# Flamingo gated cross-attention layer with fp8-rounded feed-forward and gated residuals

A Trainium2 kernel in raw Bass, and a series of changes to it. Each change is traced through the code, then its result is given.

The kernel runs three stages, each in its own `nc.Block()`: weight and mask preparation, K/V/Q projections per batch, and attention with the feed-forward part over `NQ` chunks of four heads. Every operand of the projections is split into a high and a low part, and TensorE sums three products per 128-channel block in PSUM banks that VectorE evacuates into four `stage` slots. In the attention stage TensorE computes scores once for the row maxima and once for ScalarE's `Exp`, while VectorE, Pool and SP handle maxima, denominators, normalisation and DMA traffic. Each engine runs its own instruction stream. Within a stage, explicit semaphores with running totals order the hand-overs of a buffer, and slot numbers k in `period` place the work of neighbouring chunks side by side.

## The inputs

The reference program's inputs, by name, type and shape:

~~~text
x: float32 [8, 512, 1024]
ctx_2048: float32 [8, 512, 1024]
mask_Bx1x2048_fk1: float32 [8, 1, 1024]
g_xattn: float32 [1]
g_ffn: float32 [1]
L0_xattn_Wq: float32 [512, 512]
L0_xattn_bq: float32 [512]
L0_xattn_Wk: float32 [512, 512]
L0_xattn_bk: float32 [512]
L0_xattn_Wv: float32 [512, 512]
L0_xattn_bv: float32 [512]
L0_ffn_input2: float32 [1024, 1024]
L0_ffn_scale: float32 []
L0_ffn_scale1: float32 []
~~~

## The kernel

This version passes the check below. Parts that the changes do not touch are left out, as marked.

~~~python
from contextlib import ExitStack
import concourse.bass as bass
from concourse import mybir
ALU = mybir.AluOpType
ACT = mybir.ActivationFunctionType
AX = mybir.AxisListType.X
F32 = mybir.dt.float32
F32R = mybir.dt.float32r
BF16 = mybir.dt.bfloat16
U32 = mybir.dt.uint32
P = 128
HALF = 512
EPS = 1e-5
NEG_Q, NEG_K = 8000.0, 125.0
EXPONENT_BITS = 0x7F800000
F8_MIN_NORMAL = 2.0 ** -6
ROUND_TO_4_BITS = 1.5 * 2.0 ** 20
F8_OVERFLOW = 2.0 ** 120 / 1.8
def wait(eng, sem, value):
    if isinstance(value, int) and value <= 0:
        return
    eng.wait_ge(sem, value)
def flamingo_gated_layer(nc, x, ctx, mask, g_xattn, g_ffn, Wq, bq, Wk, bk, Wv, bv, W2, scale, scale1, out):
    B, C, T = x.shape
    S = ctx.shape[2]
    HEADS, D = 16, C // 16
    CB = C // P
    QH = P // D
    QUADS = C // P
    NQ = B * QUADS
    SJ = S // P
    TH = T // HALF
    TC = HALF // P
    KC = T // P
    INV_SQRT_D = 1.0 / float(D) ** 0.5
    assert (C, T, S, D, TH) == (512, 1024, 1024, 32, 2)
    x_rows = x.rearrange("b c t -> (b c) t")
    out_rows = out.rearrange("b c t -> (b c) t")
    q_scr = nc.dram_tensor("q_scr", [B * C, T], F32, kind="Internal").ap()
    k_scr = nc.dram_tensor("k_scr", [B * C, S], F32, kind="Internal").ap()
    v_scr = nc.dram_tensor("v_scr", [NQ, S, P], F32, kind="Internal").ap()
    inv_scr = nc.dram_tensor("inv_scr", [TH, QH, HALF], F32, kind="Internal").ap()
    qx_scr = nc.dram_tensor("qx_scr", [2, B, QUADS, T], F32, kind="Internal").ap()
    kx_scr = nc.dram_tensor("kx_scr", [2, B, QUADS, S], F32, kind="Internal").ap()
    tm_scr = nc.dram_tensor("tm_scr", [B, QUADS, T], F32, kind="Internal").ap()
    ctxs = ExitStack()
    with ctxs:
        def sem(name, stack=ctxs):
            return stack.enter_context(nc.semaphore(name))
        def sb(name, shape, dt, stack=ctxs):
            return stack.enter_context(nc.sbuf_tensor(name, shape, dt))
        def pb(name, shape, dt, stack=ctxs):
            return stack.enter_context(nc.psum_tensor(name, shape, dt))
# ... lines 54 to 62 left out
        F8_STEPS = 6
        def f8_step(step, y, big, q, isnan):
            if step == 0:
                return nc.vector.tensor_scalar(big.bitcast(U32), y.bitcast(U32), EXPONENT_BITS, None, ALU.bitwise_and)
# ... lines 67 to 75 left out
        with ExitStack() as st:
# ... lines 77 to 84 left out
            with ExitStack() as su:
# ... lines 86 to 106 left out
                with nc.Block() as block:
                    @block.sync
                    def _(sp):
                        for n, w in enumerate((Wk, Wv, Wq)):
                            sp.dma_start(w_nat[:, n], w.rearrange("(a p) c -> p a c", p=P)).then_inc(w_loaded[n], 16)
                        sp.dma_start(m_nat[:, :], mask.rearrange("b o (j p) -> (b o j) p", p=P)).then_inc(mask_loaded, 16)
                        sp.dma_start(m_rows[:, :], mask.rearrange("b o t -> (b o) t")).then_inc(mask_loaded, 16)
                        wait(sp, extra_done, 3)
                        for r in range(2):
                            for q in range(QUADS):
                                sp.dma_start(qx_scr[r, :, q, :], qx[:, r, :].bitcast(F32)).then_inc(stored, 16)
                                sp.dma_start(kx_scr[r, :, q, :], kx[:, r, :].bitcast(F32)).then_inc(stored, 16)
                        for q in range(QUADS):
                            sp.dma_start(tm_scr[:, q, :], m_rows[:, :]).then_inc(stored, 16)
                        wait(sp, stored, 16 * 5 * QUADS)
                    @block.gpsimd
                    def _(pool):
                        pool.memset(ident_f[:, :], 0.0).then_inc(ident_done, 1)
                        wait(pool, ident_done, 1)
                        pool.affine_select(out=ident_f[:, :], in_=ident_f[:, :], compare_op=ALU.not_equal, fill=1.0,
                                           base=0, pattern=[[-1, P]], channel_multiplier=1).then_inc(ident_done, 1)
                        pool.memset(ones[:, :], 1.0).then_inc(ident_done, 1)
                        pool.memset(neg_half[:, :], -0.5).then_inc(ident_done, 1)
                    @block.scalar
                    def _(act):
                        act.dma_start(bias_k[:, :], bk.rearrange("(a p) -> p a", p=P), allow_slow_non_contiguous=True).then_inc(bias_loaded, 16)
                        act.dma_start(bias_q[:, :], bq.rearrange("(a p) -> p a", p=P), allow_slow_non_contiguous=True).then_inc(bias_loaded, 16)
                        act.dma_start(bias_v[:, :], bv.partition_broadcast(P)).then_inc(bias_loaded, 16)
                        for n, g in enumerate((g_xattn, g_ffn, scale, scale1)):
                            act.dma_start(gl[:, n:n + 1], g.partition_broadcast(P)).then_inc(gates_loaded, 16)
                        wait(act, gates_loaded, 64)
                        act.activation(gt[:, 0:2], gl[:, 0:2], ACT.Tanh).then_inc(tanh_done, 1)
                        for n, w in enumerate(w_names):
                            for cb in range(CB):
                                i = n * CB + cb
                                wait(act, w_turned, i + 1)
                                act.activation(w_hi[w][:, cb], bank[i % 6][:, :], ACT.Copy).then_inc(hi_done, 1)
                        wait(act, bias_loaded, 48)
                    @block.tensor
                    def _(pe):
                        wait(pe, ident_done, 2)
                        for n in range(3):
                            wait(pe, w_loaded[n], 16)
                            for cb in range(CB):
                                i = n * CB + cb
                                wait(pe, lo_done, i - 5)
                                for ob in range(CB):
                                    last = nc.tensor.transpose(bank[i % 6][:, ob * P:(ob + 1) * P],
                                                               w_nat[:, n, ob, cb * P:(cb + 1) * P], ident_f[:, :])
                                last.then_inc(w_turned, 1)
                        wait(pe, mask_loaded, 32)
                        nc.tensor.transpose(bank[7][:, 0:B * SJ], m_nat[:, :], ident_f[0:B * SJ, 0:B * SJ]).then_inc(m_turned, 1)
                    @block.vector
                    def _(dve):
                        n_chain = [0]
                        def chain(ins):
                            n_chain[0] += 1
                            ins.then_inc(chain_done, 1)
                            wait(dve, chain_done, n_chain[0])
                        wait(dve, ident_done, 2)
                        chain(nc.vector.tensor_copy(ident_r[:, :], ident_f[:, :]))
                        chain(nc.vector.tensor_copy(ident_b[:, :], ident_f[:, :]))
                        for n, w in enumerate(w_names):
                            for cb in range(CB):
                                i = n * CB + cb
                                wait(dve, hi_done, i + 1)
                                nc.vector.tensor_tensor(w_lo[w][:, cb], bank[i % 6][:, :], w_hi[w][:, cb].bitcast(F32),
                                                        ALU.subtract).then_inc(lo_done, 1)
                        wait(dve, m_turned, 1)
                        chain(nc.vector.tensor_copy(sm_cols[:, :], bank[7][:, 0:B * SJ]))
                        chain(nc.vector.tensor_scalar(qx[:, 0, :], m_rows[:, :], -NEG_Q, None, ALU.mult))
                        nc.vector.tensor_scalar(qx[:, 1, :], m_rows[:, :], 1.0, NEG_Q, ALU.subtract, ALU.mult).then_inc(extra_done, 1)
                        nc.vector.tensor_scalar(kx[:, 0, :], m_rows[:, :], 1.0, -NEG_K, ALU.subtract, ALU.mult).then_inc(extra_done, 1)
                        nc.vector.tensor_scalar(kx[:, 1, :], m_rows[:, :], 0.0, NEG_K, ALU.mult, ALU.add).then_inc(extra_done, 1)
                        wait(dve, tanh_done, 1)
                        chain(nc.vector.tensor_copy(g1[:, :], gt[:, 0:1]))
                        chain(nc.vector.tensor_copy(scl[:, :], gl[:, 2:3]))
                        chain(nc.vector.tensor_copy(scl1[:, :], gl[:, 3:4]))
                        chain(nc.vector.reciprocal(gt[:, 2:4], gl[:, 2:4]))
                        chain(nc.vector.tensor_tensor(gt[:, 2:3], gt[:, 2:3], gt[:, 3:4], ALU.mult))
                        chain(nc.vector.tensor_tensor(g2[:, :], gt[:, 1:2], gt[:, 2:3], ALU.mult))
            with ExitStack() as pr:
# ... lines 189 to 210 left out
                STG = 4
# ... lines 212 to 220 left out
                stats_done = sem("stats_done", pr)
                ve_done = sem("ve_done", pr)
                rstd_done = sem("rstd_done", pr)
                sm_set = sem("sm_set", pr)
                mbs_done = sem("mbs_done", pr)
                group_done = sem("group_done", pr)
                bank_free = sem("bank_free", pr)
                v_masked = sem("v_masked", pr)
                stage_stored = [sem(f"stage_stored{i}", pr) for i in range(STG)]
                NB = len(bank)
                GK = CB * 2
                GV = SJ
                G = 2 * GK + GV
                with nc.Block() as block:
                    @block.gpsimd
                    def _(pool):
                        with pool.Fori(0, B) as b:
                            wait(pool, ve_done, b + 1)
                            nc.gpsimd.tensor_tensor(rstd[:, :], ve[:, :], neg_half[:, :], ALU.pow).then_inc(rstd_done, 1)
                    @block.sync
                    def _(sp):
                        with sp.Fori(0, B) as b:
                            wait(sp, bank_free, NB + b * G)
                            sp.dma_start(m_b[:, :], mask[b, 0, :].partition_broadcast(P)).then_inc(m_loaded, 16)
                            for g in range(G):
                                src = stage[:, g % STG]
                                if GK <= g < GK + GV:
                                    j = g - GK
                                    wait(sp, v_masked, b * GV + j + 1)
                                    dst = v_scr[bass.ds(b * QUADS, QUADS), j * P:(j + 1) * P, :].rearrange("q s d -> s q d")
                                    src = src.rearrange("p (q d) -> p q d", q=QUADS)
                                else:
                                    wait(sp, bank_free, b * G + g + 1 + NB)
                                    to, gg = (k_scr, g) if g < GK else (q_scr, g - GK - GV)
                                    dst = to[bass.ds(b * C + (gg // 2) * P, P), (gg % 2) * HALF:(gg % 2 + 1) * HALF]
                                sp.dma_start(dst, src).then_inc(stage_stored[g % STG], 16)
                        for i in range(STG):
                            wait(sp, stage_stored[i], 16 * B * (G // STG))
                    @block.scalar
                    def _(act):
                        def load_ctx(b):
                            wait(act, clo_done, b * CB)
                            for cb in range(CB):
                                act.dma_start(c_raw[:, cb], ctx[b, cb * P:(cb + 1) * P, :]).then_inc(c_loaded[cb], 16)
                        def load_x(b):
                            wait(act, xlo_done, b * CB)
                            for cb in range(CB):
                                act.dma_start(x_raw[:, cb], x[b, cb * P:(cb + 1) * P, :]).then_inc(x_loaded[cb], 16)
                        def load_w2(b):
                            wait(act, w2_done, b)
                            act.dma_start(w2f[:, :, :], W2[bass.ds(b * (W2B * P), W2B * P), :].rearrange("(a p) n -> p a n", p=P)).then_inc(w2_loaded, 16)
                        def split_ctx(b):
                            wait(act, group_done, b * G - GK)
                            for cb in range(CB):
                                wait(act, c_loaded[cb], 16 * (b + 1))
                                nc.scalar.activation(c_hi[:, cb], c_raw[:, cb], ACT.Copy).then_inc(chi_done, 1)
                        def batch(b, more):
                            if more:
                                load_ctx(b + 1)
                            wait(act, group_done, b * G)
                            for cb in range(CB):
                                wait(act, xn_done, b * CB + cb + 1)
                                nc.scalar.activation(x_hi[:, cb], xn[:, cb], ACT.Copy).then_inc(xhi_done, 1)
                            for g in range(GK, GK + GV):
                                j = g - GK
                                wait(act, bank_free, b * G + g + 1 + NB)
                                nc.scalar.activation(stage[:, g % STG], stage[:, g % STG], ACT.Copy,
                                                     scale=sm_now[:, j:j + 1]).then_inc(v_masked, 1)
                            if more:
                                load_x(b + 1)
                                load_w2(b + 1)
                                split_ctx(b + 1)
                        load_ctx(0)
                        load_x(0)
                        load_w2(0)
                        split_ctx(0)
                        with act.Fori(0, B - 1) as b:
                            batch(b, True)
                        batch(B - 1, False)
                    @block.tensor
                    def _(pe):
                        with pe.Fori(0, B) as b:
                            for g in range(G):
                                ready, hi, lo = (clo_done, c_hi, c_lo) if g < GK + GV else (xlo_done, x_hi, x_lo)
                                wait(pe, bank_free, b * G + g + 1)
                                acc = bank[g % NB][:, :]
                                for cb in range(CB):
                                    if g in (0, GK + GV):
                                        wait(pe, ready, b * CB + cb + 1)
                                    if GK <= g < GK + GV:
                                        j = g - GK
                                        s = slice(j * P, (j + 1) * P)
                                        pairs = ((hi[:, cb, s], w_hi["v"][:, cb]), (lo[:, cb, s], w_hi["v"][:, cb]),
                                                 (hi[:, cb, s], w_lo["v"][:, cb]))
                                    else:
                                        w, gg = ("k", g) if g < GK else ("q", g - GK - GV)
                                        o = slice((gg // 2) * P, (gg // 2 + 1) * P)
                                        s = slice((gg % 2) * HALF, (gg % 2 + 1) * HALF)
                                        pairs = ((w_hi[w][:, cb, o], hi[:, cb, s]), (w_lo[w][:, cb, o], hi[:, cb, s]),
                                                 (w_hi[w][:, cb, o], lo[:, cb, s]))
                                    for n, (a, m) in enumerate(pairs):
                                        last = nc.tensor.matmul(acc, a, m, start=(cb == 0 and n == 0),
                                                                stop=(cb == CB - 1 and n == 2))
                                last.then_inc(group_done, 1)
                    @block.vector
                    def _(dve):
                        def low_ctx(b):
                            for cb in range(CB):
                                wait(dve, chi_done, b * CB + cb + 1)
                                nc.vector.tensor_tensor(c_lo[:, cb], c_raw[:, cb], c_hi[:, cb].bitcast(F32),
                                                        ALU.subtract).then_inc(clo_done, 1)
                        def evacuate(b, g):
                            wait(dve, group_done, b * G + g + 1)
                            wait(dve, stage_stored[g % STG], 16 * (b * (G // STG) + g // STG))
                            acc, to = bank[g % NB][:, :], stage[:, g % STG]
                            if GK <= g < GK + GV:
                                nc.vector.tensor_tensor(to, acc, bias_v[:, :], ALU.add).then_inc(bank_free, 1)
                            else:
                                bias, m, gg = (bias_k, m_b, g) if g < GK else (bias_q, m_bs, g - GK - GV)
                                s = slice((gg % 2) * HALF, (gg % 2 + 1) * HALF)
                                nc.vector.scalar_tensor_tensor(to, acc, bias[:, gg // 2:gg // 2 + 1], m[:, s],
                                                               ALU.add, ALU.mult).then_inc(bank_free, 1)
                        def round_w2(b):
                            wait(dve, w2_loaded, 16 * (b + 1))
                            for a in range(W2B):
                                wf = w2f[:, a]
                                q = w2q[:, bass.ds(b * W2B + a, 1), :].rearrange("p a n -> p (a n)")
                                done = (b * W2B + a) * (F8_STEPS + 1)
                                nc.vector.tensor_scalar(wf, wf, scl1[:, 0:1], None, ALU.mult).then_inc(w2_chain, 1)
                                for step in range(F8_STEPS):
                                    wait(dve, w2_chain, done + step + 1)
                                    f8_step(step, wf, w2big[:, :], q, w2nan[:, :]).then_inc(w2_chain, 1)
                                wait(dve, w2_chain, done + F8_STEPS + 1)
                            nc.vector.memset(credit[:, :], 0.0).then_inc(w2_done, 1)
                        def batch(b, more):
                            for cb in range(CB):
                                wait(dve, x_loaded[cb], 16 * (b + 1))
                                for h in range(2):
                                    nc.vector.bn_stats(stats[:, cb, h], x_raw[:, cb, h * HALF:(h + 1) * HALF]).then_inc(stats_done, 1)
                            wait(dve, v_masked, b * GV)
                            wait(dve, stats_done, 3 * CB * b + 2 * CB)
                            nc.vector.tensor_copy(sm_now[:, :], sm_cols[:, bass.ds(b * SJ, SJ)]).then_inc(sm_set, 1)
                            for cb in range(CB):
                                nc.vector.bn_aggr(mv[:, cb], stats[:, cb]).then_inc(stats_done, 1)
                            wait(dve, stats_done, 3 * CB * (b + 1))
                            nc.vector.tensor_scalar(ve[:, :], mv[:, :, 1], EPS, None, ALU.add).then_inc(ve_done, 1)
                            wait(dve, rstd_done, b + 1)
                            for cb in range(CB):
                                nc.vector.tensor_scalar(xn[:, cb], x_raw[:, cb], mv[:, cb, 0:1], rstd[:, cb:cb + 1],
                                                        ALU.subtract, ALU.mult).then_inc(xn_done, 1)
                            wait(dve, m_loaded, 16 * (b + 1))
                            wait(dve, bank_free, NB + b * G)
                            nc.vector.tensor_scalar(m_bs[:, :], m_b[:, :], INV_SQRT_D, None, ALU.mult).then_inc(mbs_done, 1)
                            for g in range(GK // 2):
                                evacuate(b, g)
                            for cb in range(CB):
                                wait(dve, xhi_done, b * CB + cb + 1)
                                nc.vector.tensor_tensor(x_lo[:, cb], xn[:, cb], x_hi[:, cb].bitcast(F32),
                                                        ALU.subtract).then_inc(xlo_done, 1)
                            for g in range(GK // 2, GK + GV // 2):
                                evacuate(b, g)
                            round_w2(b)
                            for g in range(GK + GV // 2, GK + GV):
                                evacuate(b, g)
                            if more:
                                low_ctx(b + 1)
                            wait(dve, mbs_done, b + 1)
                            for g in range(GK + GV, G):
                                evacuate(b, g)
                        nc.vector.memset(credit[:, :], 0.0).then_inc(bank_free, NB)
                        low_ctx(0)
                        with dve.Fori(0, B - 1) as b:
                            batch(b, True)
                        batch(B - 1, False)
        with ExitStack() as at:
            NSLOT = 2 * SJ * QH
            KX, KS = 98, 100
            PR = 4
            XLEAD = 24
            k_st = [sb(f"k_st{i}", [P, QH, S], F32R, at) for i in range(2)]
# ... lines 401 to 413 left out
            max_rows = sb("max_rows", [2 * QH * TC, P], F32R, at)
            o_raw = sb("o_raw", [P, TH, HALF], F32, at)
            den = sb("den", [P, HALF], F32, at)
            den_c = sb("den_c", [P, HALF // 32], F32, at)
            inv_c = sb("inv_c", [P, HALF // 32], F32, at)
            tm_c = sb("tm_c", [P, TH, HALF // 32], F32, at)
            inv_b = sb("inv_b", [P, TH, HALF], F32, at)
            res = [sb(f"res{i}", [P, T], F32, at) for i in range(2)]
            y = sb("y", [P, T], F32, at)
            big = sb("big", [P, T], F32, at)
            y8 = sb("y8", [P, T], BF16, at)
            isnan = sb("isnan", [P, T], BF16, at)
            y8_t = sb("y8_t", [P, KC, P], BF16, at)
# ... lines 427 to 470 left out
            STACK_DMAS = 8 * QH
            NORM_STEPS = 14
            def real(n):
                return not isinstance(n, int) or 0 <= n < NQ
            def maxima_at(n, k):
                return (n + 1, 1, k - XLEAD) if k >= XLEAD else (n, 0, k + NSLOT - XLEAD)
            def tile_of_max(i):
                return i // 32, i % 32 // 8, i % 8 // 2, i % 2
            def run(eng, period):
                for n in range(-2, 2):
                    period(n, n % 2)
                with eng.Fori(1, NQ // 2 - 1) as i:
                    period(2 * i, 0)
                    period(2 * i + 1, 1)
                for n in range(NQ - 2, NQ + 2):
                    period(n, n % 2)
            with nc.Block() as block:
                @block.tensor
                def _(pe):
                    def scores(n, p, k):
                        th, j, h = k // 32, k % 32 // QH, k % QH
                        if j == 0 and h == 0:
                            wait(pe, max_set, 32 * (2 * n + th + 1))
                        wait(pe, exp_done, NSLOT * n + k - 1)
                        nc.tensor.matmul(s_bank[k % 2][:, :], k_st[p][0:KS, h, j * P:(j + 1) * P],
                                         q_st[p][0:KS, th, h, :], start=True, stop=True).then_inc(scores_ready, 1)
                    def scores_for_max(m, p, i):
                        th, h, tc, sh = tile_of_max(i)
                        if i == 0:
                            wait(pe, stacked, 16 * STACK_DMAS * (m + 1))
                        wait(pe, max_done, NSLOT * m + i - 1)
                        nc.tensor.matmul(x_bank[i % 2][:, :], q_st[p][0:KX, th, h, tc * P:(tc + 1) * P],
                                         k_st[p][0:KX, h, sh * HALF:(sh + 1) * HALF],
                                         start=True, stop=True).then_inc(x_ready, 1)
                    def times_v(m, p, c):
                        th, j = c // SJ, c % SJ
                        if c == 0:
                            wait(pe, v_loaded, 16 * (m + 1))
                        if j == 0:
                            wait(pe, o_copied, 2 * m + th)
# ... lines 511 to 573 left out
                def _(act):
                    def exp(n, k):
                        c, h = k // QH, k % QH
                        if h == 0:
                            wait(act, pv_done, 2 * SJ * n + c - PR + 1)
                            wait(act, pair_done, SJ * n + c // 2 - PR // 2 + 1)
                        wait(act, scores_ready, NSLOT * n + k + 1)
                        nc.scalar.activation(probs[:, c % PR, h, :], s_bank[k % 2][:, :], ACT.Exp).then_inc(exp_done, 1)
                    def copy_o(m, th):
                        wait(act, pv_done, 2 * SJ * m + SJ * (th + 1))
                        wait(act, norm_done, NORM_STEPS * (m - 1) + 1)
                        nc.scalar.activation(o_raw[:, th], o_bank[:, :], ACT.Copy).then_inc(o_copied, 1)
                    def copy_den(m, th):
                        wait(act, den_done, SJ * m + 4 * (th + 1))
                        wait(act, den_moved, 16 * QH * (2 * m + th))
                        nc.scalar.activation(den[:, :], d_bank[:, :], ACT.Copy).then_inc(den_copied, 1)
                    def copy_max(m, th):
                        wait(act, max_turned, 2 * m + th + 1)
                        wait(act, max_set, 32 * (2 * m + th))
                        nc.scalar.activation(max_rows[:, :], m_bank[0:2 * QH * TC, 0:P], ACT.Copy).then_inc(max_copied, 1)
                    def copy_y8(m):
                        wait(act, y8_turned, m + 1)
                        wait(act, ffn_done, 2 * m)
                        nc.scalar.activation(y8_t[:, :, :].rearrange("p k m -> p (k m)"), f_bank_b, ACT.Copy).then_inc(y8_copied, 1)
                    def split_hi(m, what):
                        if what == 0:
                            wait(act, raw_loaded, 32 * (m + 1))
                            wait(act, stacked, 16 * STACK_DMAS * m)
                        hi, raw = ((k_hi, k_raw), (q_hi, q_raw))[what]
                        nc.scalar.activation(hi[:, :], raw[:, :], ACT.Copy).then_inc(hi_done, 1)
                    def period(n, p):
                        for k in range(NSLOT):
                            if real(n):
                                exp(n, k)
                            if k == 5 and real(n - 1):
                                copy_o(n - 1, 1)
                            if k == 12 and real(n - 1):
                                copy_den(n - 1, 1)
                            if k == 28 and real(n):
                                copy_max(n, 1)
                            if k == 37 and real(n):
                                copy_o(n, 0)
                            if k == 44 and real(n):
                                copy_den(n, 0)
                            if k in (47, 50) and real(n + 2):
                                split_hi(n + 2, (k - 47) // 3)
                            if k == 55 and real(n - 1):
                                copy_y8(n - 1)
                            if k == 60 and real(n + 1):
                                copy_max(n + 1, 0)
                    run(act, period)
                @block.vector
                def _(dve):
# ... lines 627 to 634 left out
                    def negate_max(m, th):
# ... lines 636 to 641 left out
                        R = QH * TC
                        nc.vector.tensor_scalar(neg_max[:, 0:R], row_max[:, :], -1.0, None, ALU.mult).then_inc(negmax_done, 1)
                        wait(dve, negmax_done, done + 2)
                        nc.vector.scalar_tensor_tensor(neg_max[:, R:2 * R], row_max[:, :], -1.0, neg_max[:, 0:R].bitcast(F32),
                                                       ALU.mult, ALU.subtract).then_inc(negmax_done, 1)
                    def invert(m, th):
                        done = 2 * (2 * m + th)
                        wait(dve, den_moved, 16 * QH * (2 * m + th + 1))
                        wait(dve, inv_moved, 16 * (2 * m + th))
                        nc.vector.reciprocal(inv_c[:, :], den_c[:, :]).then_inc(inv_done, 1)
                        wait(dve, inv_done, done + 1)
                        wait(dve, tm_loaded, 16 * QH * (m + 1))
                        nc.vector.scalar_tensor_tensor(inv_c[:, :], inv_c[:, :], g1[:, 0:1], tm_c[:, th], ALU.mult,
                                                       ALU.mult).then_inc(inv_done, 1)
                    def norm(m, p, step):
                        x1 = res[p]
                        if step != 4:
                            wait(dve, norm_done, NORM_STEPS * m + step)
                        if step == 0:
                            wait(dve, o_copied, 2 * (m + 1))
                            wait(dve, inv_spread, 16 * QH * 2 * (m + 1))
                            ins = nc.vector.tensor_tensor(y[:, :], o_raw[:, :, :].rearrange("p a t -> p (a t)"),
                                                          inv_b[:, :, :].rearrange("p a t -> p (a t)"), ALU.mult)
                        elif step == 1:
                            wait(dve, res_loaded, 16 * (m + 1))
                            ins = nc.vector.tensor_tensor(x1[:, :], x1[:, :], y[:, :], ALU.add)
                        elif step in (2, 3):
                            ins = nc.vector.bn_stats(st2[:, step - 2], x1[:, (step - 2) * HALF:(step - 1) * HALF])
                        elif step == 4:
                            ins = nc.vector.bn_aggr(mv2[:, :], st2[:, :, :])
                        elif step == 5:
                            wait(dve, rs2_done, m)
                            ins = nc.vector.tensor_scalar(ve2[:, :], mv2[:, 1:2], EPS, None, ALU.add)
                        elif step == 6:
                            wait(dve, rs2_done, m + 1)
                            ins = nc.vector.tensor_tensor(rss[:, :], rs2[:, :], scl[:, :], ALU.mult)
                        elif step == 7:
                            ins = nc.vector.tensor_scalar(y[:, :], x1[:, :], mv2[:, 0:1], rss[:, 0:1], ALU.subtract, ALU.mult)
                        else:
                            if step == 11:
                                wait(dve, y8_turned, m)
                            ins = f8_step(step - 8, y[:, :], big[:, :], y8[:, :], isnan[:, :])
                        ins.then_inc(norm_done, 1)
                    def add_ffn(m, p, half):
                        s = slice(half * HALF, (half + 1) * HALF)
                        wait(dve, ffn_done, 2 * m + half + 1)
                        nc.vector.scalar_tensor_tensor(res[p][:, s], f_bank[:, :], g2[:, 0:1], res[p][:, s], ALU.mult,
                                                       ALU.add).then_inc(ffn_added, 1)
                    NORM_AT = {28: 0, 31: 1, 33: 2, 34: 3, 35: 4, 36: 5, 40: 6, 41: 7, 43: 8, 44: 9, 46: 10, 48: 11,
                               50: 12, 51: 13}
                    def period(n, p):
                        for k in range(NSLOT):
                            m, odd, i = maxima_at(n, k)
                            if NORM_AT.get(k) == 4 and real(n - 1):
                                wait(dve, norm_done, NORM_STEPS * (n - 1) + 4)
                            if real(m):
                                maximum(m, i)
                            if k == 11 and real(n - 2):
                                add_ffn(n - 2, p, 0)
                            if k == 16 and real(n - 1):
                                invert(n - 1, 1)
# ... lines 703 to 714 left out
                def _(pool):
                    def add_pair(n, r):
                        wait(pool, exp_done, NSLOT * n + 2 * QH * (r + 1))
                        wait(pool, den_done, SJ * n + r - 1)
                        a = 2 * r % PR
                        nc.gpsimd.tensor_tensor(pair_sum[:, r % 2], probs[:, a], probs[:, a + 1], ALU.add).then_inc(pair_done, 1)
                    def split_lo(m, what):
                        wait(pool, hi_done, 2 * m + what + 1)
                        hi, lo, raw = ((k_hi, k_lo, k_raw), (q_hi, q_lo, q_raw))[what]
                        nc.gpsimd.tensor_tensor(lo[:, :], raw[:, :], hi[:, :].bitcast(F32), ALU.subtract).then_inc(lo_done, 1)
                    def period(n, p):
                        for r in range(SJ):
                            if real(n):
                                add_pair(n, r)
                            if r == 3 and real(n - 1):
                                wait(pool, norm_done, NORM_STEPS * (n - 1) + 6)
                                nc.gpsimd.tensor_tensor(rs2[:, :], ve2[:, :], neg_half[:, 0:1], ALU.pow).then_inc(rs2_done, 1)
                            if r in (5, 6) and real(n + 2):
                                split_lo(n + 2, r - 5)
                    for i in range(2):
                        nc.gpsimd.memset(k_st[i][96:P, :, :].bitcast(F32), 1.0).then_inc(init_done, 1)
                        wait(pool, init_done, i + 1)
                    nc.gpsimd.memset(neg_max[:, :].bitcast(F32), 0.0).then_inc(init_done, 1)
                    run(pool, period)
                @block.sync
                def _(sp):
                    qx_q = qx_scr.rearrange("r b q t -> r (b q) t")
                    kx_q = kx_scr.rearrange("r b q t -> r (b q) t")
                    tm_q = tm_scr.rearrange("b q t -> (b q) t")
                    def stack(m, p):
# ... lines 745 to 748 left out
                        for h in range(QH):
                            rows = slice(D * h, D * (h + 1))
                            for at, part in ((0, k_hi), (32, k_hi), (64, k_lo)):
                                sp.dma_start(k_st[p][at:at + D, h, :].bitcast(F32), part[rows, :].bitcast(F32)).then_inc(stacked, 16)
                            sp.dma_start(k_st[p][96:98, h, :].bitcast(F32), kx_q[:, bass.ds(m, 1), :].rearrange("r o t -> r (o t)")).then_inc(stacked, 16)
                            for at, part in ((0, q_hi), (32, q_lo), (64, q_hi)):
                                sp.dma_start(q_st[p][at:at + D, :, h, :].bitcast(F32), part[rows, :].bitcast(F32).rearrange("d (a t) -> d a t", a=TH)).then_inc(stacked, 16)
                            sp.dma_start(q_st[p][96:98, :, h, :].bitcast(F32), qx_q[:, bass.ds(m, 1), :].rearrange("r o (a t) -> r (o a) t", a=TH)).then_inc(stacked, 16)
                    def load_v(m, p):
                        wait(sp, pv_done, 2 * SJ * (m - 1))
                        sp.dma_start(v_t[p][:, :, :], v_scr[bass.ds(m, 1), :, :].rearrange("o (j s) d -> s (o j) d", s=P)).then_inc(v_loaded, 16)
                    def load_raw(m):
                        wait(sp, lo_done, 2 * m)
                        wait(sp, hi_done, 2 * m)
                        sp.dma_start(k_raw[:, :], k_scr[bass.ds(m * P, P), :]).then_inc(raw_loaded, 16)
                        sp.dma_start(q_raw[:, :], q_scr[bass.ds(m * P, P), :]).then_inc(raw_loaded, 16)
                    def move_den(m, th):
                        wait(sp, den_copied, 2 * m + th + 1)
                        for h in range(QH):
                            sp.dma_start(den_c[D * h:D * (h + 1), :], den[D * h:D * h + 1, :]).then_inc(den_moved, 16)
                    def move_inv(m, th):
                        wait(sp, inv_done, 2 * (2 * m + th + 1))
                        sp.dma_start(inv_scr[th].rearrange("h (u v) -> (h u) v", u=D), inv_c[:, :]).then_inc(inv_moved, 16)
                        wait(sp, inv_moved, 16 * (2 * m + th + 1))
                        wait(sp, norm_done, NORM_STEPS * (m - 1) + 1)
                        for h in range(QH):
                            sp.dma_start(inv_b[D * h:D * (h + 1), th, :], inv_scr[th, h, :].partition_broadcast(D)).then_inc(inv_spread, 16)
                    def load_tm(m):
                        wait(sp, inv_spread, 16 * QH * 2 * m)
                        for h in range(QH):
                            sp.dma_start(tm_c[D * h:D * (h + 1), :, :], tm_q[bass.ds(m, 1), :].rearrange("o (a u v) -> u (o a) v", a=TH, u=D)).then_inc(tm_loaded, 16)
                    def set_max(m, th, p):
                        wait(sp, max_copied, 2 * m + th + 1)
                        R = QH * TC
                        for r in range(2):
                            sp.dma_start(q_st[p][KX + r:KX + r + 1, th, :, :].bitcast(F32),
                                         max_rows[r * R:(r + 1) * R, :].bitcast(F32)).then_inc(max_set, 16)
                    def load_res(m, p):
                        wait(sp, out_stored, 16 * (m - 1))
                        sp.dma_start(res[p][:, :], x_rows[bass.ds(m * P, P), :]).then_inc(res_loaded, 16)
                    def store(m, p):
                        wait(sp, ffn_added, 2 * (m + 1))
                        sp.dma_start(out_rows[bass.ds(m * P, P), :], res[p][:, :]).then_inc(out_stored, 16)
                    def period(n, p):
                        if real(n + 1):
# ... lines 794 to 809 left out
                        if real(n + 1):
                            set_max(n + 1, 0, 1 - p)
                    wait(sp, init_done, 3)
                    run(sp, period)
                    wait(sp, out_stored, 16 * NQ)
_INS = ['x', 'ctx_2048', 'mask_Bx1x2048_fk1', 'g_xattn', 'g_ffn', 'L0_xattn_Wq', 'L0_xattn_bq', 'L0_xattn_Wk',
        'L0_xattn_bk', 'L0_xattn_Wv', 'L0_xattn_bv', 'L0_ffn_input2', 'L0_ffn_scale', 'L0_ffn_scale1']
def kernel(**inputs):
# ... lines 818 to 823 left out
    for name in _INS:
        a = _np.ascontiguousarray(inputs[name])
        arrays[f"in_{name}_dram"] = a
        args.append(nc.dram_tensor(f"in_{name}_dram", a.shape, _mybir.dt.from_np(a.dtype), kind="ExternalInput").ap())
    shape = arrays["in_x_dram"].shape
    args.append(nc.dram_tensor("out_0_dram", shape, _mybir.dt.float32, kind="ExternalOutput").ap())
# ... lines 830 to 833 left out
~~~

## The check

Each version is built for the chip and then run in the instruction-level simulator with its race detector on. The run must end, and the outputs must be finite and agree with the reference within bounds. A version can fail by a data race (a PSUM bank conflict among them), a semaphore race, a deadlock, NaN or inf, wrong values, a read of memory that it has not written, or a refusal by the build. The simulator fills memory that was never written with NaN and refuses most reads of bytes that still belong to an earlier tile.

## Change 1, to the kernel above

~~~diff
--- before.py
+++ after.py
@@ -39,7 +39,7 @@
     q_scr = nc.dram_tensor("q_scr", [B * C, T], F32, kind="Internal").ap()
     k_scr = nc.dram_tensor("k_scr", [B * C, S], F32, kind="Internal").ap()
     v_scr = nc.dram_tensor("v_scr", [NQ, S, P], F32, kind="Internal").ap()
-    inv_scr = nc.dram_tensor("inv_scr", [TH, QH, HALF], F32, kind="Internal").ap()
+    inv_scr = nc.dram_tensor("inv_scr", [QH, HALF], F32, kind="Internal").ap()
     qx_scr = nc.dram_tensor("qx_scr", [2, B, QUADS, T], F32, kind="Internal").ap()
     kx_scr = nc.dram_tensor("kx_scr", [2, B, QUADS, S], F32, kind="Internal").ap()
     tm_scr = nc.dram_tensor("tm_scr", [B, QUADS, T], F32, kind="Internal").ap()
@@ -357,10 +357,7 @@
                                 wait(dve, x_loaded[cb], 16 * (b + 1))
                                 for h in range(2):
                                     nc.vector.bn_stats(stats[:, cb, h], x_raw[:, cb, h * HALF:(h + 1) * HALF]).then_inc(stats_done, 1)
-                            wait(dve, v_masked, b * GV)
-                            wait(dve, stats_done, 3 * CB * b + 2 * CB)
-                            nc.vector.tensor_copy(sm_now[:, :], sm_cols[:, bass.ds(b * SJ, SJ)]).then_inc(sm_set, 1)
-                            for cb in range(CB):
+                                wait(dve, stats_done, 3 * CB * b + 3 * cb + 2)
                                 nc.vector.bn_aggr(mv[:, cb], stats[:, cb]).then_inc(stats_done, 1)
                             wait(dve, stats_done, 3 * CB * (b + 1))
                             nc.vector.tensor_scalar(ve[:, :], mv[:, :, 1], EPS, None, ALU.add).then_inc(ve_done, 1)
@@ -368,6 +365,8 @@
                             for cb in range(CB):
                                 nc.vector.tensor_scalar(xn[:, cb], x_raw[:, cb], mv[:, cb, 0:1], rstd[:, cb:cb + 1],
                                                         ALU.subtract, ALU.mult).then_inc(xn_done, 1)
+                            wait(dve, v_masked, b * GV)
+                            nc.vector.tensor_copy(sm_now[:, :], sm_cols[:, bass.ds(b * SJ, SJ)]).then_inc(sm_set, 1)
                             wait(dve, m_loaded, 16 * (b + 1))
                             wait(dve, bank_free, NB + b * G)
                             nc.vector.tensor_scalar(m_bs[:, :], m_b[:, :], INV_SQRT_D, None, ALU.mult).then_inc(mbs_done, 1)
@@ -417,6 +416,7 @@
             den_c = sb("den_c", [P, HALF // 32], F32, at)
             inv_c = sb("inv_c", [P, HALF // 32], F32, at)
             tm_c = sb("tm_c", [P, TH, HALF // 32], F32, at)
+            inv_rows = sb("inv_rows", [QH, HALF], F32, at)
             inv_b = sb("inv_b", [P, TH, HALF], F32, at)
             res = [sb(f"res{i}", [P, T], F32, at) for i in range(2)]
             y = sb("y", [P, T], F32, at)
@@ -655,8 +655,7 @@
                                                        ALU.mult).then_inc(inv_done, 1)
                     def norm(m, p, step):
                         x1 = res[p]
-                        if step != 4:
-                            wait(dve, norm_done, NORM_STEPS * m + step)
+                        wait(dve, norm_done, NORM_STEPS * m + step)
                         if step == 0:
                             wait(dve, o_copied, 2 * (m + 1))
                             wait(dve, inv_spread, 16 * QH * 2 * (m + 1))
@@ -692,8 +691,6 @@
                     def period(n, p):
                         for k in range(NSLOT):
                             m, odd, i = maxima_at(n, k)
-                            if NORM_AT.get(k) == 4 and real(n - 1):
-                                wait(dve, norm_done, NORM_STEPS * (n - 1) + 4)
                             if real(m):
                                 maximum(m, i)
                             if k == 11 and real(n - 2):
@@ -764,17 +761,19 @@
                         sp.dma_start(q_raw[:, :], q_scr[bass.ds(m * P, P), :]).then_inc(raw_loaded, 16)
                     def move_den(m, th):
                         wait(sp, den_copied, 2 * m + th + 1)
+                        wait(sp, inv_done, 2 * (2 * m + th))
                         for h in range(QH):
                             sp.dma_start(den_c[D * h:D * (h + 1), :], den[D * h:D * h + 1, :]).then_inc(den_moved, 16)
                     def move_inv(m, th):
                         wait(sp, inv_done, 2 * (2 * m + th + 1))
-                        sp.dma_start(inv_scr[th].rearrange("h (u v) -> (h u) v", u=D), inv_c[:, :]).then_inc(inv_moved, 16)
+                        wait(sp, inv_spread, 16 * QH * (2 * m + th))
+                        sp.dma_start(inv_scr.rearrange("h (u v) -> (h u) v", u=D), inv_c[:, :]).then_inc(inv_moved, 16)
                         wait(sp, inv_moved, 16 * (2 * m + th + 1))
                         wait(sp, norm_done, NORM_STEPS * (m - 1) + 1)
                         for h in range(QH):
-                            sp.dma_start(inv_b[D * h:D * (h + 1), th, :], inv_scr[th, h, :].partition_broadcast(D)).then_inc(inv_spread, 16)
+                            sp.dma_start(inv_b[D * h:D * (h + 1), th, :], inv_scr[h, :].partition_broadcast(D)).then_inc(inv_spread, 16)
                     def load_tm(m):
-                        wait(sp, inv_spread, 16 * QH * 2 * m)
+                        wait(sp, inv_done, 4 * m)
                         for h in range(QH):
                             sp.dma_start(tm_c[D * h:D * (h + 1), :, :], tm_q[bass.ds(m, 1), :].rearrange("o (a u v) -> u (o a) v", a=TH, u=D)).then_inc(tm_loaded, 16)
                     def set_max(m, th, p):
~~~

The change shares one `inv_scr` between halves, pairs each `bn_aggr` with its `bn_stats`, moves the `sm_now` copy later, adds `inv_rows`, and alters waits in `norm`, `period`, `move_den`, `move_inv` and `load_tm`. Two things are to be checked: whether every read of `inv_scr` for one half lands before the next half's write, and whether `invert` has finished reading `tm_c` before `load_tm` refills it.

`QH` is `P // D` = 4, so each `move_inv` issues four DMAs that read `inv_scr`, and each adds 16 to `inv_spread`: 64 per half. With h = 2 * m + th, `wait(sp, inv_spread, 16 * QH * (2 * m + th))` asks for 64h before half h is written. SP has not yet issued half h's own reads, so 64h is the full count of the h earlier halves. The Trainium skill's page on DMA says that a full count means all the data has landed. The earlier reads are over before the write.

`invert` adds two to `inv_done` per half, the second from the `scalar_tensor_tensor` that reads `tm_c[:, th]`. Two halves make four per chunk, and `load_tm` waits for 4 * m. Chunk m's own `reciprocal` cannot fill that count: it waits for `inv_moved` at 32 * m, and `move_inv` issues the last of those writes only after `inv_done` reached 4 * m. Every earlier read of `tm_c` is complete at the refill.

Verdict: it passes the check.

Result: the version passed the check.

## Change 2, on top of change 1

This one passes the check and is taken as given; a later change starts from it.

~~~diff
--- before.py
+++ after.py
@@ -416,7 +416,6 @@
             den_c = sb("den_c", [P, HALF // 32], F32, at)
             inv_c = sb("inv_c", [P, HALF // 32], F32, at)
             tm_c = sb("tm_c", [P, TH, HALF // 32], F32, at)
-            inv_rows = sb("inv_rows", [QH, HALF], F32, at)
             inv_b = sb("inv_b", [P, TH, HALF], F32, at)
             res = [sb(f"res{i}", [P, T], F32, at) for i in range(2)]
             y = sb("y", [P, T], F32, at)
~~~

## Change 3, on top of change 2

~~~diff
--- before.py
+++ after.py
@@ -654,7 +654,8 @@
                                                        ALU.mult).then_inc(inv_done, 1)
                     def norm(m, p, step):
                         x1 = res[p]
-                        wait(dve, norm_done, NORM_STEPS * m + step)
+                        if step != 4:
+                            wait(dve, norm_done, NORM_STEPS * m + step)
                         if step == 0:
                             wait(dve, o_copied, 2 * (m + 1))
                             wait(dve, inv_spread, 16 * QH * 2 * (m + 1))
~~~

The change makes `norm` skip its wait on `norm_done` at step 4, the `bn_aggr` step, and keeps it at all other steps. Two things are to be checked: whether both `bn_stats` writes to `st2` are ordered before `bn_aggr` reads it, and whether `mv2` is complete before step 5 reads it into `ve2`.

Step 2 writes `st2[:, 0]` and step 3 writes `st2[:, 1]`, each a `bn_stats` that adds one to `norm_done`. Step 3 waits for 14 * m + 3, which covers steps 0 to 2, so the first part is complete. Of the waits on `norm_done`, only one for 14 * m + 4 covers the second part. `if step != 4:` now skips it, and `period` in the version it starts from holds no `norm_done` wait ahead of slot 35. `bn_aggr` reads `st2[:, :, :]` with step 3's write unordered.

Sharing an engine does not close this. The Trainium skill's VectorE page says that the drain does not make a same-engine read-after-write safe. It measured that one VectorE op in between removes the stale read, yet such an op is no wait, and for the last two chunks `real(m)` is false at slot 35, so `period` issues no `maximum` there.

Step 5 waits for 14 * m + 5, which needs step 4's own increment, so `mv2` is complete for `ve2`. The race on `st2` remains.

Verdict: it fails with a data race.

Result: the version failed with a data race.

~~~text
RaceCondition: Single-core race (core 0)
READ(st2) without proper synchronization with prior op WRITE(st2) which is DVE instruction #657, but this READ is only synchronized with DVE instructions through #655.
Prior Instruction I-6293 : DVE BNStats wait:S[norm_done]>=3 out=[dt.float32@st2_set+6:[[12, 128], [1, 6]]] in=[dt.float32@res0_set+512:[[1024, 128], [1, 512]]]  update:S[norm_done]++1
Current Instruction I-6296 : DVE BNStatsAggregate out=[dt.float32@mv2_set:[[2, 128], [1, 2]]] in=[dt.float32@st2_set:[[12, 128], [1, 12]]]  update:S[norm_done]++1
~~~

## Change 4, to the kernel above

~~~diff
--- before.py
+++ after.py
@@ -357,10 +357,7 @@
                                 wait(dve, x_loaded[cb], 16 * (b + 1))
                                 for h in range(2):
                                     nc.vector.bn_stats(stats[:, cb, h], x_raw[:, cb, h * HALF:(h + 1) * HALF]).then_inc(stats_done, 1)
-                            wait(dve, v_masked, b * GV)
-                            wait(dve, stats_done, 3 * CB * b + 2 * CB)
-                            nc.vector.tensor_copy(sm_now[:, :], sm_cols[:, bass.ds(b * SJ, SJ)]).then_inc(sm_set, 1)
-                            for cb in range(CB):
+                                wait(dve, stats_done, 3 * CB * b + 3 * cb + 2)
                                 nc.vector.bn_aggr(mv[:, cb], stats[:, cb]).then_inc(stats_done, 1)
                             wait(dve, stats_done, 3 * CB * (b + 1))
                             nc.vector.tensor_scalar(ve[:, :], mv[:, :, 1], EPS, None, ALU.add).then_inc(ve_done, 1)
@@ -692,8 +689,6 @@
                     def period(n, p):
                         for k in range(NSLOT):
                             m, odd, i = maxima_at(n, k)
-                            if NORM_AT.get(k) == 4 and real(n - 1):
-                                wait(dve, norm_done, NORM_STEPS * (n - 1) + 4)
                             if real(m):
                                 maximum(m, i)
                             if k == 11 and real(n - 2):
@@ -733,7 +728,6 @@
                                 split_lo(n + 2, r - 5)
                     for i in range(2):
                         nc.gpsimd.memset(k_st[i][96:P, :, :].bitcast(F32), 1.0).then_inc(init_done, 1)
-                        wait(pool, init_done, i + 1)
                     nc.gpsimd.memset(neg_max[:, :].bitcast(F32), 0.0).then_inc(init_done, 1)
                     run(pool, period)
                 @block.sync
@@ -764,6 +758,7 @@
                         sp.dma_start(q_raw[:, :], q_scr[bass.ds(m * P, P), :]).then_inc(raw_loaded, 16)
                     def move_den(m, th):
                         wait(sp, den_copied, 2 * m + th + 1)
+                        wait(sp, inv_done, 2 * (2 * m + th))
                         for h in range(QH):
                             sp.dma_start(den_c[D * h:D * (h + 1), :], den[D * h:D * h + 1, :]).then_inc(den_moved, 16)
                     def move_inv(m, th):
~~~

The change pairs each `bn_aggr` with its `bn_stats`, deletes the `sm_now` copy with its `v_masked` wait, removes the `norm_done` wait in `period` and the `init_done` waits between memsets, and adds an `inv_done` wait in `move_den`. Two things are to be checked: whether `st2` is complete before `norm` step 4 reads it, and whether `sm_now` holds the current batch's columns when ScalarE scales `stage`.

Steps 2 and 3 of `norm` write the two parts of `st2`, and step 4's `bn_aggr` reads both. `if step != 4:` still skips step 4's own wait, and the line of `period` that waited for `NORM_STEPS * (n - 1) + 4` is gone. Step 3's wait for 14 * m + 3 covers only steps 0 to 2, so the write of `st2[:, 1]` races with the read. That fault sits in the attention block, as do the memsets without `init_done` waits, and this block follows the projection block.

`sm_now` is used in the projection block. The diff deletes the `tensor_copy` that filled it from `sm_cols`, while ScalarE keeps `scale=sm_now[:, j:j + 1]`. ScalarE's guard is `wait(act, bank_free, b * G + g + 1 + NB)`, and the credit of `NB` and `evacuate` supply that count without the copy. In batch 0, at g = `GK` = 8 and j = 0, the ninth evacuation releases ScalarE. It reads column 0 of a buffer that was never written, in the first batch, before any chunk reaches `norm`.

Verdict: it reads memory that it has not written, or goes out of bounds.

Result: the version read memory that it had not written, or went out of bounds.

~~~text
RuntimeError: Attempt to read data for sbuf tensor sm_now (id: 43) accessed memory that's uninitialized
~~~
